# A change to a kernel

A Trainium2 kernel in raw Bass. Each change is traced through the code before it is run; then its result is given, and at the end why.

## The inputs

From the reference program:

~~~python
kernel_name = 'mk_rec_standalone_d1_rec_r8_6c65bb'
~~~

The reference program's inputs, by name, type and shape:

~~~text
r_dense_x: float32 [512, 13]
r_cat_idx: int32 [512, 26]
L0_rec_emb_table: float32 [26, 12500, 128]
L0_rec_Wd1: float32 [13, 512]
L0_rec_bd1: float32 [512]
L0_rec_Wd2: float32 [512, 256]
L0_rec_bd2: float32 [256]
L0_rec_Wdf: float32 [256, 128]
L0_rec_bdf: float32 [128]
L0_rec_Wt1: float32 [479, 1024]
L0_rec_bt1: float32 [1024]
L0_rec_Wt2: float32 [1024, 1024]
L0_rec_bt2: float32 [1024]
L0_rec_Wt3: float32 [1024, 512]
L0_rec_bt3: float32 [512]
L0_rec_Wt4: float32 [512, 256]
L0_rec_bt4: float32 [256]
L0_rec_Wo: float32 [256, 1]
L0_rec_bo: float32 [1]
~~~

## The kernel

This version passes the check below. Lines that stand in the diff are not repeated here, as marked.

~~~python
import concourse.bass as bass
from concourse import mybir
from contextlib import ExitStack
F32 = mybir.dt.float32
F32R = mybir.dt.float32r
I32 = mybir.dt.int32
U32 = mybir.dt.uint32
ALU = mybir.AluOpType
ACT = mybir.ActivationFunctionType
P = 128
N_CAT, N_CONT, E, VOCAB = 26, 13, 128, 12500
BATCH = 512
TILES = BATCH // P
BOT = [N_CONT, 512, 256, E]
NZ = N_CAT + 1
HALF = NZ // 2
PAIRS = NZ * HALF
PAIR_CHUNKS = 3
IC = NZ // PAIR_CHUNKS
PC = IC * HALF
TOP = [PAIRS + E, 1024, 1024, 512, 256]
M1, M2, M3 = (n // P for n in TOP[1:4])
# ... lines 23 to 35 stand in the diff
for _name, _n in (("bd1", 4), ("bd2", 2), ("bdf", 1), ("bt1", M1), ("bt2", M2), ("bt3", M3), ("bo", 1)):
    COLS[_name] = _at
    _at += _n
N_SMALL = _at
def at_least(engine, sem, n):
    if n > 0:
        engine.wait_ge(sem, n)
def build(nc, x_t, cat_idx, emb, small, rows4, wd1, wd2, wdf, wt1, wt2, wt3, wt4, out):
    ctx = ExitStack()
    with ctx:
        def sb(name, shape, dt=F32, where=ctx):
            return where.enter_context(nc.sbuf_tensor(name, shape, dt))
        def pb(name, shape, dt=F32):
            return ctx.enter_context(nc.psum_tensor(name, shape, dt))
        def sem(name):
# ... lines 51 to 67 stand in the diff
        ident = sb("ident", [P, P])
        row_of = sb("row_of", [P, TILES, N_CAT], I32)
        act = sb("act", [P, 4, P])
        a3 = sb("a3", [P, M3, P])
        logits = sb("logits", [P, TILES])
# ... lines 73 to 88 stand in the diff
        a2l = sb("a2l", [P, M2, P], F32R)
        xc = act[:].rearrange("p a b -> p (a b)")[0:N_CONT, :]
# ... lines 91 to 103 stand in the diff
        idx_in = sem("idx_in")
        bottom_in = sem("bottom_in")
# ... lines 106 to 120 stand in the diff
        pre_out = sem("pre_out")
# ... lines 122 to 133 stand in the diff
        l1_ready = sem("l1_ready")
        l1_out = sem("l1_out")
        a1_hi = sem("a1_hi")
        a2_hi = sem("a2_hi")
        a_lo = sem("a_lo")
        l2_ready = sem("l2_ready")
        l3_ready = sem("l3_ready")
        raw_ready = sem("raw_ready")
        turned = sem("turned")
        relu_act = sem("relu_act")
        relu_dve = sem("relu_dve")
        a3_ready = sem("a3_ready")
        l4_ready = sem("l4_ready")
        z4_ready = sem("z4_ready")
# ... lines 148 to 168 stand in the diff
            sp.dma_start(idx[:], cat_idx.rearrange("(t p) c -> p t c", p=P)).then_inc(idx_in, 16)
            sp.dma_start(wd1_sb[:], wd1).then_inc(bottom_in, 16)
            sp.dma_start(xc[:], x_t).then_inc(bottom_in, 16)
            sp.dma_start(sm[:], small).then_inc(small_in, 16)
# ... lines 173 to 202 stand in the diff
            sp.wait_ge(out_done, 16 * TILES)
        @block.gpsimd
        def _(pool):
            pool.iota(base[:], pattern=[[0, TILES], [VOCAB, N_CAT]], base=0, channel_multiplier=0).then_inc(base_made, 1)
            pool.memset(ident[:], 0.0).then_inc(ident_made, 1)
            pool.wait_ge(ident_made, 1)
            pool.affine_select(out=ident[:], in_=ident[:], compare_op=ALU.not_equal, fill=1.0, base=0,
# ... lines 210 to 224 stand in the diff
                pe.wait_ge(bottom_in, 32)
                n = 0
                for m in range(4):
                    at_least(pe, bot_out, n - 1)
                    pe.matmul(mp[:, n % 2, :], wd1_sb[:, m * P:(m + 1) * P], xc[:], start=True, stop=True).then_inc(bot_ready, 1)
                    n += 1
                pe.wait_ge(wd2_in, 32)
                for m in range(2):
                    at_least(pe, bot_out, n - 1)
                    for k in range(4):
                        if m == 0:
                            pe.wait_ge(bot_out, k + 1)
                        last = pe.matmul(mp[:, n % 2, :], wd2_sb[:, k, m * P:(m + 1) * P], h1[:, k, :], start=(k == 0), stop=(k == 3))
                    last.then_inc(bot_ready, 1)
                    n += 1
                for k in range(2):
                    pe.wait_ge(bot_out, 4 + k + 1)
                    last = pe.matmul(mp[:, n % 2, :], wdf_sb[:, k, :], h2[:, k, :], start=(k == 0), stop=(k == 1))
                last.then_inc(bot_ready, 1)
            def dense_products(m):
                if m == 0:
                    pe.wait_ge(bot_out, 7)
                elif m >= 2:
                    pe.wait_ge(pre_out, m - 1)
                pe.matmul(mp[:, (m + 1) % 2, :], w1d[:, m * P:(m + 1) * P], dense_t[:], start=True, stop=True).then_inc(pre_ready, 1)
# ... lines 250 to 279 stand in the diff
                last.then_inc(pairs_ready, 1)
            def layer_1(t, m):
                if m == 0:
                    pe.wait_ge(xt_ready, t + 1)
                if m == 4 and t == 0:
                    pe.wait_ge(pre_out, M1)
                if m >= 5:
                    pe.wait_ge(l1_out, M1 * t + m - 4)
                for k in range(PAIR_CHUNKS):
                    last = pe.matmul(l1_bank(m), w1[0:PC, k, m * P:(m + 1) * P], xt[0:PC, k, :], start=(k == 0), stop=(k == PAIR_CHUNKS - 1))
                last.then_inc(l1_ready, 1)
            def product(o, ah, al, wh, wl, k, n, cols, between):
                pe.matmul(o, al[:, k, :], wh[:, k, cols], start=(k == 0), stop=False)
                between()
                pe.matmul(o, ah[:, k, :], wl[:, k, cols], start=False, stop=False)
                between()
                last = pe.matmul(o, ah[:, k, :], wh[:, k, cols], start=False, stop=(k == n - 1))
                if k < n - 1:
                    between()
                return last
            def turn(t, h):
                pe.wait_ge(raw_ready, 3 * t + h + 1)
                if h == 1:
                    pe.wait_ge(relu_act, 4 * t + 2)
                    pe.wait_ge(relu_dve, 4 * t + 2)
                for c in range(4):
                    o = tp[:, c // 2, (c % 2) * P:(c % 2 + 1) * P] if h < 2 else tp[:, 1, c * P:(c + 1) * P]
# ... lines 307 to 321 stand in the diff
                        at_least(pe, z4_ready, t)
                    for k in range(M1):
                        if h == 0 and k % 2 == 0:
# ... lines 325 to 340 stand in the diff
                    last = product(mp[:, 0, :], a2h, a2l, w3h, w3l, k, M2, slice(0, TOP[3]), lambda: None)
                last.then_inc(l3_ready, 1)
            def layer_4(t):
                if t == 0:
                    pe.wait_ge(w4_in, 16)
                for k in range(M3):
                    pe.wait_ge(a3_ready, M3 * t + k + 1)
                    last = pe.matmul(mp[:, 1, 0:TOP[4]], a3[:, k, :], w4[:, k, :], start=(k == 0), stop=(k == M3 - 1))
# ... lines 349 to 367 stand in the diff
                        turn(t - 1, 2)
                    if t >= 1 and m == 5:
# ... lines 370 to 388 stand in the diff
                sc.activation(dst, mp[:, n % 2, :], ACT.Relu, bias=bias(name, m)).then_inc(bot_out, 1)
# ... lines 390 to 404 stand in the diff
                for c in range(2):
                    sc.activation(act[:, c, :], tp[:, 0, c * P:(c + 1) * P], ACT.Relu, bias=bias("bt2", 4 * h + c)).then_inc(relu_act, 1)
            def copy_sums(t, h, bank, ready, n):
                sc.wait_ge(ready, n)
                sc.copy(raw[:, h % 2, :], mp[:, bank, :]).then_inc(raw_ready, 1)
            def relu_3(t):
                sc.wait_ge(turned, 3 * t + 3)
                for c in range(M3):
                    sc.activation(a3[:, c, :], tp[:, 1, c * P:(c + 1) * P], ACT.Relu, bias=bias("bt3", c)).then_inc(a3_ready, 1)
            def sigmoid(t):
                sc.wait_ge(logits_ready, t + 1)
                sc.activation(probs[:, t:t + 1], logits[:, t:t + 1], ACT.Sigmoid, bias=bias("bo", 0)).then_inc(probs_ready, 1)
# ... lines 417 to 448 stand in the diff
                    sc.wait_ge(l1_out, M1 * t + 2 * n + 2)
# ... lines 450 to 475 stand in the diff
        @block.vector
        def _(ve):
            ve.wait_ge(idx_in, 16)
            ve.tensor_scalar(idx_clip[:], idx[:], float(-VOCAB), float(VOCAB - 1), ALU.max, ALU.min).then_inc(idx_step, 1)
            ve.wait_ge(idx_step, 1)
            ve.tensor_scalar(idx_neg[:], idx_clip[:], 0.0, float(VOCAB), ALU.is_lt, ALU.mult).then_inc(idx_step, 1)
            ve.wait_ge(idx_step, 2)
            ve.tensor_tensor(idx[:], idx_clip[:], idx_neg[:], ALU.add).then_inc(idx_step, 1)
            ve.wait_ge(idx_step, 3)
# ... lines 485 to 514 stand in the diff
            def layer_1_out(t, m):
                ve.wait_ge(l1_ready, M1 * t + m + 1)
                at_least(ve, a_lo, 8 * t + m // 2 - 1)
                ve.tensor_tensor(act[:, m % 4, :], l1_bank(m), pre[:, m, t * P:(t + 1) * P], ALU.add).then_inc(l1_out, 1)
            def layer_1_lo(t, n):
                ve.wait_ge(a1_hi, 4 * t + n + 1)
                ve.scalar_tensor_tensor(out=a1l[:, 2 * n:2 * n + 2, :], in0=act[:, 2 * (n % 2):2 * (n % 2) + 2, :], scalar=0.0,
                                        in1=a1h[:, 2 * n:2 * n + 2, :].bitcast(F32), op0=ALU.max, op1=ALU.subtract).then_inc(a_lo, 1)
            def half_2(t, h):
                ve.wait_ge(turned, 3 * t + h + 1)
                ve.wait_ge(a_lo, 8 * t + 4 + 2 * h)
                for c in range(2):
                    ve.tensor_scalar(act[:, 2 + c, :], tp[:, 1, c * P:(c + 1) * P], bias("bt2", 4 * h + 2 + c), 0.0,
                                     ALU.add, ALU.max).then_inc(relu_dve, 1)
                for n, relus in ((0, relu_act), (1, relu_dve)):
                    k = 4 * h + 2 * n
                    ve.wait_ge(relus, 4 * t + 2 * h + 2)
                    ve.tensor_copy(a2h[:, k:k + 2, :], act[:, 2 * n:2 * n + 2, :]).then_inc(a2_hi, 1)
                    ve.wait_ge(a2_hi, 4 * t + 2 * h + n + 1)
                    ve.tensor_tensor(a2l[:, k:k + 2, :], act[:, 2 * n:2 * n + 2, :], a2h[:, k:k + 2, :].bitcast(F32), ALU.subtract).then_inc(a_lo, 1)
            def last_layers(t):
                ve.wait_ge(l4_ready, t + 1)
                ve.tensor_tensor(z4[:, 0, :], mp[:, 1, 0:TOP[4]], b4_wo[:, 0, :], ALU.add).then_inc(z4_ready, 1)
# ... lines 538 to 563 stand in the diff
                    if n < M1 // 2 - 1:
                        layer_1_out(t, 2 * n + 2)
                        layer_1_out(t, 2 * n + 3)
# ... lines 567 to 587 stand in the diff
    rows = []
    for i in range(NZ):
        for d in range(1, HALF + 1):
            lo, hi = sorted((i, (i + d) % NZ))
            rows.append(lo * (2 * NZ - lo - 1) // 2 + hi - lo - 1)
    return rows
def kernel(**inputs):
    import numpy as np
    import concourse.bacc as bacc
    from concourse.bass_utils import run_bass_kernel_spmd as run
    a = {k.replace("L0_rec_", ""): np.asarray(v) for k, v in inputs.items()}
    small = np.concatenate([np.broadcast_to(a[n], (P, 1)) if n == "bo" else a[n].reshape(-1, P).T for n in COLS], axis=1)
    order = pair_rows() + list(range(PAIRS, PAIRS + E))
    laid_out = {
        "x_t": a["r_dense_x"].T, "cat_idx": a["r_cat_idx"], "emb": a["emb_table"], "small": small,
        "rows4": np.concatenate([a["bt4"].reshape(1, -1), a["Wo"].reshape(1, -1)], axis=1), "wd1": a["Wd1"], "wd2": a["Wd2"], "wdf": a["Wdf"],
        "wt1": a["Wt1"][order], "wt2": a["Wt2"], "wt3": a["Wt3"], "wt4": a["Wt4"],
    }
    nc = bacc.Bacc("TRN2", target_bir_lowering=False, num_devices=1)
    arrays, args = {}, []
    for name, x in laid_out.items():
        x = np.ascontiguousarray(x)
        arrays[f"in_{name}"] = x
        args.append(nc.dram_tensor(f"in_{name}", x.shape, mybir.dt.from_np(x.dtype), kind="ExternalInput").ap())
    args.append(nc.dram_tensor("out_0", (BATCH, 1), F32, kind="ExternalOutput").ap())
    build(nc, *args)
    r = run(nc, [arrays], core_ids=[0])
    return r.results[0]["out_0"]
~~~

## The check

Each version is built for the chip and then run in the instruction-level simulator with its race detector on. The run must end, and the outputs must be finite and agree with the reference within bounds. A version can fail by a data race, a semaphore race, a deadlock, NaN or inf, wrong values, a read of memory that it has not written, or a refusal by the build. The simulator fills memory that was never written with NaN and refuses most reads of bytes that still belong to an earlier tile. The race detector takes semaphore waits and drains, with what follows from them, as order. Queue order serves between TensorE's matmuls and transposes, except in the row-tile case below; on another engine it does not order a compute instruction's write after an earlier compute instruction's read, whatever the distance. It also counts as data races, when nothing orders them, two engines on one PSUM bank and 32-partition quadrant, reads included; two matmuls from different row tiles of one tiling mode into one bank and quadrant; and two Pool instructions in which different Q7 cores both read or both write the same 16 partitions, the cores being counted from each operand's start partition. A wait on an engine's compute instruction covers its earlier compute instructions. Most reads of SBUF or PSUM bytes last written under another tensor's name are refused, padding included.

## Change 1, to the kernel above

~~~diff
--- before.py
+++ after.py
@@ -23,13 +23,13 @@
 HALF2 = TOP[2] // 2
 Q = 4
 GROUPS = P // Q
-GRAM_M = 32 * (Q - 1) + NZ
-ROUND = 8
+NZE = NZ + NZ % 2
+GRAM_M = 32 * (Q - 1) + NZE
+ROUND = 4
 ROUNDS = GROUPS // ROUND
 ZG = 4
 Z_GROUPS = [(f, min(ZG, N_CAT - f)) for f in range(0, N_CAT, ZG)]
 NG = len(Z_GROUPS)
-FEATURE_SLOTS = 28
 SPLIT_LOADS = M1 + M2 // 2
 COLS = {}
 _at = 0
@@ -51,17 +51,19 @@
             return ctx.enter_context(nc.semaphore(name))
         w1 = sb("w1", [P, PAIR_CHUNKS, TOP[1]])
         w2h = sb("w2h", [P, M1, TOP[2]], F32R)
+        w3h = sb("w3h", [P, M2, TOP[3]], F32R)
+        with ExitStack() as whole:
+            w2 = sb("w2", [P, M1, TOP[2]], where=whole)
+            w3 = sb("w3", [P, M2, TOP[3]], where=whole)
         w2l = sb("w2l", [P, M1, TOP[2]], F32R)
-        w3h = sb("w3h", [P, M2, TOP[3]], F32R)
         w3l = sb("w3l", [P, M2, TOP[3]], F32R)
         w4 = sb("w4", [P, M3, TOP[4]])
         sm = sb("sm", [P, N_SMALL])
         b4_wo = sb("b4_wo", [P, 2, TOP[4]])
-        rows = [sb(f"rows{h}", [P, N_CAT, E]) for h in range(2)]
-        zt = sb("zt", [P, GROUPS, Q, 32])
+        rows = sb("rows", [P, N_CAT, E])
+        zt = sb("zt", [P, GROUPS, 2, Q, 32], F32R)
         s_ij = sb("s_ij", [P, NZ, GROUPS])
-        xb = sb("xb", [P, NZ + HALF, 32])
-        xp = sb("xp", [P, NZ, HALF])
+        raw = sb("raw", [P, 2, HALF2])
         xt = sb("xt", [P, PAIR_CHUNKS, P])
         dense_t = sb("dense_t", [P, BATCH])
         pre = sb("pre", [P, M1, BATCH])
@@ -73,16 +75,18 @@
         probs = sb("probs", [P, TILES])
         table_warm = sb("table_warm", [P, 1])
         with ExitStack() as start:
-            w1d = sb("w1d", [P, TOP[1]], where=start)
-            wd2_sb = sb("wd2_sb", [P, 4, BOT[2]], where=start)
             with ExitStack() as first:
                 wdf_sb = sb("wdf_sb", [P, 2, BOT[3]], where=first)
                 idx = sb("idx", [P, TILES, N_CAT], I32, where=first)
                 idx_clip = sb("idx_clip", [P, TILES, N_CAT], I32, where=first)
                 idx_neg = sb("idx_neg", [P, TILES, N_CAT], I32, where=first)
                 base = sb("base", [P, TILES, N_CAT], I32, where=first)
-            stage_a = sb("stage_a", [P, 1024], where=start)
-            stage_b = sb("stage_b", [P, 1024], where=start)
+            xb = sb("xb", [P, NZ + HALF, 32], where=start)
+            xw = sb("xw", [P, HALF, 2, HALF], where=start)
+            xp = sb("xp", [P, NZ, HALF], where=start)
+            sb("gap", [P, 2 * M1 * P - 32 * (NZ + HALF) - 2 * HALF * HALF - PAIRS], where=start)
+            w1d = sb("w1d", [P, TOP[1]], where=start)
+            wd2_sb = sb("wd2_sb", [P, 4, BOT[2]], where=start)
         a1h = sb("a1h", [P, M1, P], F32R)
         a1l = sb("a1l", [P, M1, P], F32R)
         a2h = sb("a2h", [P, M2, P], F32R)
@@ -91,13 +95,7 @@
         wd1_sb = a3[:].rearrange("p a b -> p (a b)")[0:N_CONT, :]
         h1 = pre[:, 0:4, :]
         h2 = pre[:, 4:6, :]
-        raw = xb[:].rearrange("p j i -> p (j i)")[:, 0:2 * HALF2].rearrange("p (h n) -> p h n", h=2)
         z4 = s_ij[:].rearrange("p j g -> p (j g)")[:, 0:2 * TOP[4]].rearrange("p (h n) -> p h n", h=2)
-        slots = [rows[1][:, 8 * i:8 * i + 8, :].rearrange("p f e -> p (f e)") for i in range(3)]
-        slots += [pre[:, 6:8, :].rearrange("p m n -> p (m n)"), stage_a[:], stage_b[:]]
-        SLOT = [0, 1, 2, 3, 0, 1, 2, 3, 5, 4, 5, 4]
-        IN_ROWS = 7
-        before = [max([j for j in range(n) if SLOT[j] == SLOT[n]], default=-1) for n in range(SPLIT_LOADS)]
         tp = pb("tp", [P, 2, 512])
         gp = pb("gp", [P, 4, 512])
         mp = pb("mp", [P, 2, 512])
@@ -106,15 +104,15 @@
         small_in = sem("small_in")
         wd2_in = sem("wd2_in")
         w1d_in = sem("w1d_in")
-        w1_in = sem("w1_in")
+        w1_in = [sem(f"w1_in{c}") for c in range(PAIR_CHUNKS)]
         w4_in = sem("w4_in")
         rows4_in = sem("rows4_in")
-        slot_in = [sem(f"slot_in{i}") for i in range(len(slots))]
+        w_in = [sem(f"w_in{n}") for n in range(SPLIT_LOADS)]
         base_made = sem("base_made")
         ident_made = sem("ident_made")
         zeroed = sem("zeroed")
         idx_step = sem("idx_step")
-        gathered = [[sem(f"gathered{h}_{g}") for g in range(NG)] for h in range(2)]
+        gathered = [sem(f"gathered{g}") for g in range(NG)]
         bot_ready = sem("bot_ready")
         bot_out = sem("bot_out")
         pre_ready = sem("pre_ready")
@@ -122,12 +120,13 @@
         w_hi = sem("w_hi")
         w_lo = sem("w_lo")
         ft_ready = sem("ft_ready")
-        zt_act = sem("zt_act")
-        zt_dve = sem("zt_dve")
+        zt_hi = sem("zt_hi")
+        zt_lo = sem("zt_lo")
         gram_ready = sem("gram_ready")
-        ex_act = sem("ex_act")
-        ex_dve = sem("ex_dve")
+        ex_half = sem("ex_half")
+        ex_done = sem("ex_done")
         xb_ready = sem("xb_ready")
+        xw_ready = sem("xw_ready")
         xp_ready = sem("xp_ready")
         pairs_ready = sem("pairs_ready")
         xt_ready = sem("xt_ready")
@@ -148,21 +147,31 @@
         logits_ready = sem("logits_ready")
         probs_ready = sem("probs_ready")
         out_done = sem("out_done")
-        def w_part(w2, w3, n):
-            return w2[:, n, :] if n < M1 else w3[:, 2 * (n - M1):2 * (n - M1) + 2, :].rearrange("p k n -> p (k n)")
         def bias(name, m):
             return sm[:, COLS[name] + m:COLS[name] + m + 1]
         def l1_bank(m):
             return gp[:, m % 5, 0:P] if m % 5 < 4 else mp[:, 0, 0:P]
-        def extract(copy, r, q):
-            b = 2 * (r % 2)
-            src = gp[32 * q:32 * q + NZ, b:b + 2, 0:4 * Q * NZ].rearrange("p k (g c) -> p k g c", g=4)[:, :, :, NZ * q:NZ * (q + 1)]
-            dst = s_ij[32 * q:32 * q + NZ, :, ROUND * r:ROUND * (r + 1)].rearrange("p j (k g) -> p k g j", k=2)
-            return copy(dst, src)
-        def evacuate_features(copy, g):
+        def blocks(a, r, q):
+            b, n = 2 * (r % 2), 2 * Q * NZE
+            pairs = gp[32 * q:32 * q + NZ, b:b + 2, 0:2 * n].rearrange("p k (g c) -> p k g c", g=2)
+            return pairs[:, :, :, NZE * (Q * a + q):NZE * (Q * a + q) + NZ]
+        def sums(r, q):
+            return s_ij[32 * q:32 * q + NZ, :, ROUND * r:ROUND * (r + 1)].rearrange("p j (k g) -> p k g j", k=2)
+        def zt_features(part, g):
             f0, nf = Z_GROUPS[g]
-            return copy(zt[:, :, :, f0:f0 + nf].rearrange("p g q f -> p f q g"),
-                        gp[:, g % 4, 0:nf * P].rearrange("p (f q g) -> p f q g", f=nf, q=Q))
+            return zt[:, :, part, :, f0:f0 + nf].rearrange("p g q f -> p f q g")
+        def transposed(g):
+            nf = Z_GROUPS[g][1]
+            return gp[:, g % 4, 0:nf * P].rearrange("p (f q g) -> p f q g", f=nf, q=Q)
+        def zt_dense(part):
+            return zt[:, :, part, :, N_CAT].rearrange("p g q -> p q g")
+        def dense(t):
+            return dense_t[:, t * P:(t + 1) * P].rearrange("p (q g) -> p q g", q=Q)
+        def split_weights(n):
+            if n < M1:
+                return [w[:, n, :] for w in (w2, w2h, w2l)]
+            k = 2 * (n - M1)
+            return [w[:, k:k + 2, :].rearrange("p k n -> p (k n)") for w in (w3, w3h, w3l)]
         block = ctx.enter_context(nc.Block())
         @block.sync
         def _(sp):
@@ -173,30 +182,32 @@
             sp.dma_start(wd2_sb[:], wd2.rearrange("(k p) n -> p k n", p=P)).then_inc(wd2_in, 16)
             sp.dma_start(wdf_sb[:], wdf.rearrange("(k p) n -> p k n", p=P)).then_inc(wd2_in, 16)
             def load_to_split(n):
-                at_least(sp, w_lo, before[n] + 1)
-                if n == SLOT.index(4):
-                    sp.wait_ge(bot_out, 7)
-                    sp.wait_ge(idx_step, 4)
-                dst = slots[SLOT[n]]
+                dst = split_weights(n)[0]
                 if n < M1:
                     src = wt2[n * P:(n + 1) * P, :]
                 else:
                     k = 2 * (n - M1)
                     src = wt3[k * P:(k + 2) * P, :].rearrange("(k p) n -> p k n", p=P)
                     dst = dst.rearrange("p (k n) -> p k n", k=2)
-                sp.dma_start(dst, src).then_inc(slot_in[SLOT[n]], 16)
-            for n in range(4):
-                load_to_split(n)
+                sp.dma_start(dst, src).then_inc(w_in[n], 16)
+            load_to_split(0)
             sp.dma_start(w1d[:], wt1[PAIRS:PAIRS + E, :]).then_inc(w1d_in, 16)
-            for n in range(4, M1):
+            for n in range(1, M1):
+                if n >= 3:
+                    sp.wait_ge(w_in[n - 2], 16)
                 load_to_split(n)
             for c in range(PAIR_CHUNKS):
-                sp.dma_start(w1[0:PC, c, :], wt1[c * PC:(c + 1) * PC, :]).then_inc(w1_in, 16)
+                if c < 2:
+                    sp.wait_ge(w_in[M1 - 2 + c], 16)
+                else:
+                    sp.wait_ge(w1_in[0], 16)
+                sp.dma_start(w1[0:PC, c, :], wt1[c * PC:(c + 1) * PC, :]).then_inc(w1_in[c], 16)
+            sp.wait_ge(gathered[NG - 1], 16 * Z_GROUPS[NG - 1][1])
+            for n in range(M1, SPLIT_LOADS):
+                load_to_split(n)
             sp.dma_start(w4[:], wt4.rearrange("(k p) n -> p k n", p=P)).then_inc(w4_in, 16)
             sp.dma_start(b4_wo[:].rearrange("p a n -> p (a n)"),
                          bass.AP(tensor=rows4.tensor, offset=rows4.offset, ap=[[0, P], [1, 2 * TOP[4]]])).then_inc(rows4_in, 16)
-            for n in range(M1, SPLIT_LOADS):
-                load_to_split(n)
             for t in range(TILES):
                 sp.wait_ge(probs_ready, t + 1)
                 sp.dma_start(out[t * P:(t + 1) * P, :], probs[:, t:t + 1]).then_inc(out_done, 16)
@@ -210,15 +221,14 @@
                                pattern=[[-1, P]], channel_multiplier=1).then_inc(ident_made, 1)
             pool.wait_ge(idx_step, 4)
             for t in range(TILES):
-                if t == 1:
-                    pool.wait_ge(w_lo, IN_ROWS)
-                at_least(pool, ft_ready, NG * (t - 1))
                 for g, (f0, nf) in enumerate(Z_GROUPS):
+                    if t >= 1:
+                        pool.wait_ge(ft_ready, NG * (t - 1) + g + 1)
                     for f in range(f0, f0 + nf):
                         pool.indirect_dma_start(
-                            out=rows[t % 2][:, f, :], out_offset=None, in_=emb.rearrange("c v e -> (c v) e"),
+                            out=rows[:, f, :], out_offset=None, in_=emb.rearrange("c v e -> (c v) e"),
                             in_offset=bass.IndirectOffsetOnAxis(ap=row_of[:, t, f:f + 1].bitcast(U32), axis=0),
-                        ).then_inc(gathered[t % 2][g], 16)
+                        ).then_inc(gathered[g], 16)
         @block.tensor
         def _(pe):
             def bottom():
@@ -250,30 +260,28 @@
             def transpose_feature(t, f):
                 g, n = f // ZG, f % ZG
                 if n == 0:
-                    pe.wait_ge(gathered[t % 2][g], 16 * Z_GROUPS[g][1] * (t // 2 + 1))
-                    if g >= 4 and g % 2 == 0:
-                        pe.wait_ge(zt_act, 4 * t + g // 2 - 1)
-                    elif g >= 4:
-                        pe.wait_ge(zt_dve, 4 * t + g // 2)
-                    elif g == 0 and t >= 1:
-                        pe.wait_ge(l1_out, M1 * t)
-                feature = pe.transpose(gp[:, g % 4, n * P:(n + 1) * P], rows[t % 2][:, f, :], ident[:])
+                    pe.wait_ge(gathered[g], 16 * Z_GROUPS[g][1] * (t + 1))
+                    if g >= 4:
+                        pe.wait_ge(zt_lo, (1 + NG) * t + 1 + g - 3)
+                    elif t >= 1:
+                        pe.wait_ge(l1_out, M1 * (t - 1) + min(6 + g, M1))
+                feature = pe.transpose(gp[:, g % 4, n * P:(n + 1) * P], rows[:, f, :], ident[:])
                 if n == Z_GROUPS[g][1] - 1:
                     feature.then_inc(ft_ready, 1)
-            def gram(t, r):
-                if r == 0:
-                    pe.wait_ge(zt_act, 4 * t + 4)
-                    pe.wait_ge(zt_dve, 4 * t + 4)
-                if r >= 2:
-                    pe.wait_ge(ex_act, ROUNDS * t + r - 1)
-                    pe.wait_ge(ex_dve, ROUNDS * t + r - 1)
-                for k in range(ROUND):
-                    g = ROUND * r + k
-                    last = pe.matmul(gp[0:GRAM_M, 2 * (r % 2) + k // 4, Q * NZ * (k % 4):Q * NZ * (k % 4 + 1)],
-                                     zt[:, g, :, :].rearrange("p q f -> p (q f)")[:, 0:GRAM_M], zt[:, g, :, 0:NZ], start=True, stop=True)
-                last.then_inc(gram_ready, 1)
+            def gram(t, g):
+                r, k = g // ROUND, g % ROUND
+                if g == 0:
+                    pe.wait_ge(zt_lo, (1 + NG) * (t + 1))
+                if k == 0 and r >= 2:
+                    pe.wait_ge(ex_done, ROUNDS * t + r - 1)
+                n = 2 * Q * NZE
+                last = pe.matmul(gp[0:GRAM_M, 2 * (r % 2) + k // 2, n * (k % 2):n * (k % 2 + 1)],
+                                 zt[:, g, 0, :, :].rearrange("p q f -> p (q f)")[:, 0:GRAM_M], zt[:, g, :, :, 0:NZE], start=True, stop=True)
+                if k == ROUND - 1:
+                    last.then_inc(gram_ready, 1)
             def transpose_pairs(t):
-                pe.wait_ge(xp_ready, t + 1)
+                pe.wait_ge(xp_ready, 2 * (t + 1))
+                at_least(pe, relu_act, 4 * t)
                 for c in range(PAIR_CHUNKS):
                     src = xp[:, IC * c:IC * (c + 1), :].rearrange("p i d -> p (i d)")
                     last = pe.transpose(tp[0:PC, 0, c * P:(c + 1) * P], src, ident[:])
@@ -307,15 +315,17 @@
                     last = pe.transpose(o, raw[:, h % 2, c * P:(c + 1) * P], ident[:])
                 last.then_inc(turned, 1)
             def layer_2(t):
-                done = [0]
-                def next_feature():
-                    done[0] += 1
-                    f = done[0] * N_CAT // FEATURE_SLOTS
-                    if t + 1 < TILES and f <= N_CAT and f > (done[0] - 1) * N_CAT // FEATURE_SLOTS:
-                        transpose_feature(t + 1, f - 1)
                 if t == 0:
                     pe.wait_ge(w_lo, M1)
-                for h in range(2):
+                for h, step, steps, first_slot in ((0, transpose_feature, N_CAT, 3), (1, gram, GROUPS, 5)):
+                    slots = 3 * M1 - 1 - first_slot
+                    done = [0]
+                    def next_steps():
+                        done[0] += 1
+                        n = done[0] - first_slot
+                        if n >= 1 and t + 1 < TILES:
+                            for s in range((n - 1) * steps // slots, n * steps // slots):
+                                step(t + 1, s)
                     if h == 0:
                         pe.wait_ge(l1_out, M1 * t + 5)
                     else:
@@ -325,16 +335,15 @@
                             pe.wait_ge(a_lo, 8 * t + k // 2 + 1)
                         if h == 1 and k == 4:
                             turn(t, 0)
-                        last = product(mp[:, h, :], a1h, a1l, w2h, w2l, k, M1, slice(h * HALF2, (h + 1) * HALF2),
-                                       next_feature if h == 1 or k >= 6 else lambda: None)
+                        last = product(mp[:, h, :], a1h, a1l, w2h, w2l, k, M1, slice(h * HALF2, (h + 1) * HALF2), next_steps)
                     last.then_inc(l2_ready, 1)
             def layer_3(t):
                 if t == 0:
                     pe.wait_ge(w_lo, SPLIT_LOADS)
                 for k in range(M2):
-                    if k == 1 and t + 1 == TILES:
+                    if k == 2:
                         turn(t, 1)
-                    if k == 6 and t + 1 < TILES:
+                    if k == 7 and t + 1 < TILES:
                         transpose_pairs(t + 1)
                     if k % 2 == 0:
                         pe.wait_ge(a_lo, 8 * t + 4 + k // 2 + 1)
@@ -349,19 +358,20 @@
                 last.then_inc(l4_ready, 1)
             bottom()
             pe.wait_ge(ident_made, 2)
+            pe.wait_ge(w1d_in, 16)
             for f in range(4 * ZG):
                 transpose_feature(0, f)
-            pe.wait_ge(w1d_in, 16)
             for m in range(4):
                 dense_products(m)
             for f in range(4 * ZG, N_CAT):
                 transpose_feature(0, f)
-            for r in range(ROUNDS):
-                gram(0, r)
-            for m in range(4, M1):
-                dense_products(m)
+            for g in range(GROUPS):
+                gram(0, g)
+                if g % ROUND == ROUND - 1 and g // ROUND % 2:
+                    dense_products(4 + g // ROUND // 2)
             transpose_pairs(0)
-            pe.wait_ge(w1_in, 48)
+            for c in range(PAIR_CHUNKS):
+                pe.wait_ge(w1_in[c], 16)
             for t in range(TILES):
                 for m in range(M1):
                     if t >= 1 and m == 2:
@@ -370,19 +380,15 @@
                         layer_4(t - 1)
                     layer_1(t, m)
                 layer_2(t)
-                if t + 1 < TILES:
-                    for r in range(ROUNDS):
-                        if r == 1:
-                            turn(t, 1)
-                        gram(t + 1, r)
                 layer_3(t)
             turn(TILES - 1, 2)
             layer_4(TILES - 1)
         @block.scalar
         def _(sc):
             def split_hi(n):
-                sc.wait_ge(slot_in[SLOT[n]], 16 * (SLOT[:n + 1].count(SLOT[n])))
-                sc.copy(w_part(w2h, w3h, n), slots[SLOT[n]]).then_inc(w_hi, 1)
+                weights, high, _ = split_weights(n)
+                sc.wait_ge(w_in[n], 16)
+                sc.copy(high, weights).then_inc(w_hi, 1)
             def bottom_out(n):
                 name, m, dst = (("bd1", n, h1[:, n, :]) if n < 4 else ("bd2", n - 4, h2[:, n - 4, :]) if n < 6 else ("bdf", 0, dense_t[:]))
                 sc.wait_ge(bot_ready, n + 1)
@@ -390,15 +396,24 @@
             def dense_products_out(m):
                 sc.wait_ge(pre_ready, m + 1)
                 sc.activation(pre[:, m, :], mp[:, (m + 1) % 2, :], ACT.Identity, bias=bias("bt1", m)).then_inc(pre_out, 1)
+            def dense_feature(t):
+                sc.wait_ge(bot_out, 7)
+                at_least(sc, gram_ready, ROUNDS * t)
+                sc.copy(zt_dense(0), dense(t)).then_inc(zt_hi, 1)
             def features(t, g):
                 sc.wait_ge(ft_ready, NG * t + g + 1)
-                evacuate_features(sc.copy, g).then_inc(zt_act, 1)
+                sc.copy(zt_features(0, g), transposed(g)).then_inc(zt_hi, 1)
             def gram(t, r):
                 if r == 0:
                     at_least(sc, xb_ready, 2 * t)
+                    at_least(sc, logits_ready, t - 1)
                 sc.wait_ge(gram_ready, ROUNDS * t + r + 1)
-                extract(sc.copy, r, 0)
-                extract(sc.copy, r, 1).then_inc(ex_act, 1)
+                for q in range(Q):
+                    sc.activation(sums(r, q), blocks(0, r, q), ACT.Copy, scale=0.5).then_inc(ex_half, 1)
+            def wrap_columns(t):
+                sc.wait_ge(xb_ready, 2 * t + 1)
+                sc.copy(xw[:, :, 0, :], xb[:, NZ - HALF:NZ, NZ - HALF:NZ])
+                sc.copy(xw[:, :, 1, :], xb[:, NZ - HALF:NZ, 0:HALF]).then_inc(xw_ready, 1)
             def relu_half(t, h):
                 sc.wait_ge(turned, 3 * t + h + 1)
                 sc.wait_ge(a_lo, 8 * t + 4 + 2 * h)
@@ -417,32 +432,33 @@
             sc.wait_ge(ident_made, 2)
             sc.activation(table_warm[:], ident[:, 0:1], ACT.Relu)
             sc.wait_ge(small_in, 16)
-            for n in range(4):
+            for n in range(5):
                 bottom_out(n)
             split_hi(0)
+            bottom_out(5)
             split_hi(1)
-            bottom_out(4)
+            bottom_out(6)
+            dense_feature(0)
             split_hi(2)
+            features(0, 0)
             split_hi(3)
-            bottom_out(5)
+            features(0, 1)
             split_hi(4)
-            bottom_out(6)
+            features(0, 2)
             split_hi(5)
-            sc.wait_ge(zeroed, 2)
-            features(0, 0)
-            features(0, 2)
+            features(0, 3)
             for m in range(4):
                 dense_products_out(m)
                 if m % 2:
                     split_hi(6 + m // 2)
-            features(0, 4)
-            features(0, 6)
+            for g in range(4, NG):
+                features(0, g)
+            sc.wait_ge(zeroed, 1)
             for r in range(ROUNDS):
                 gram(0, r)
-                if r < 2:
-                    split_hi(M1 + r)
-            for m in range(4, M1):
-                dense_products_out(m)
+                if r % 2 == 1:
+                    dense_products_out(4 + r // 2)
+            wrap_columns(0)
             for t in range(TILES):
                 more = t + 1 < TILES
                 for n in range(M1 // 2):
@@ -450,26 +466,25 @@
                     sc.activation(a1h[:, 2 * n:2 * n + 2, :], act[:, 2 * (n % 2):2 * (n % 2) + 2, :], ACT.Relu).then_inc(a1_hi, 1)
                     if t >= 1 and n == 0:
                         relu_3(t - 1)
-                    if t == 0 and n < 2:
-                        split_hi(M1 + 2 + n)
+                if more:
+                    dense_feature(t + 1)
                 if t >= 1:
                     sigmoid(t - 1)
                 if more:
-                    features(t + 1, 0)
+                    for g in range(NG):
+                        features(t + 1, g)
+                        if t == 0 and g < SPLIT_LOADS - M1:
+                            split_hi(M1 + g)
                 copy_sums(t, 0, 0, l2_ready, 2 * t + 1)
-                if more:
-                    features(t + 1, 2)
-                relu_half(t, 0)
-                if more:
-                    features(t + 1, 4)
-                    features(t + 1, 6)
+                for r in range(ROUNDS):
+                    if r == 3:
+                        relu_half(t, 0)
+                    if more:
+                        gram(t + 1, r)
                 copy_sums(t, 1, 1, l2_ready, 2 * t + 2)
-                if more:
-                    gram(t + 1, 0)
                 relu_half(t, 1)
                 if more:
-                    for r in range(1, ROUNDS):
-                        gram(t + 1, r)
+                    wrap_columns(t + 1)
                 copy_sums(t, 2, 0, l3_ready, t + 1)
             relu_3(TILES - 1)
             sigmoid(TILES - 1)
@@ -485,30 +500,37 @@
             ve.wait_ge(base_made, 1)
             ve.tensor_tensor(row_of[:], idx[:], base[:], ALU.add).then_inc(idx_step, 1)
             ve.memset(s_ij[:], 0.0).then_inc(zeroed, 1)
-            ve.memset(zt[:, :, :, NZ:32], 0.0).then_inc(zeroed, 1)
+            ve.memset(zt[:, :, :, :, NZ:32].bitcast(F32), 0.0).then_inc(zeroed, 1)
             def split_lo(n):
+                weights, high, low = split_weights(n)
                 ve.wait_ge(w_hi, n + 1)
-                ve.tensor_tensor(w_part(w2l, w3l, n), slots[SLOT[n]], w_part(w2h, w3h, n).bitcast(F32), ALU.subtract).then_inc(w_lo, 1)
+                ve.tensor_tensor(low, weights, high.bitcast(F32), ALU.subtract).then_inc(w_lo, 1)
             def dense_feature(t):
-                at_least(ve, gram_ready, ROUNDS * t)
-                ve.tensor_copy(zt[:, :, :, N_CAT].rearrange("p g q -> p q g"),
-                               dense_t[:, t * P:(t + 1) * P].rearrange("p (q g) -> p q g", q=Q)).then_inc(zt_dve, 1)
+                ve.wait_ge(zt_hi, (1 + NG) * t + 1)
+                ve.tensor_tensor(zt_dense(1), dense(t), zt_dense(0).bitcast(F32), ALU.subtract).then_inc(zt_lo, 1)
             def features(t, g):
-                ve.wait_ge(ft_ready, NG * t + g + 1)
-                evacuate_features(ve.tensor_copy, g).then_inc(zt_dve, 1)
+                ve.wait_ge(zt_hi, (1 + NG) * t + g + 2)
+                ve.tensor_tensor(zt_features(1, g), transposed(g), zt_features(0, g).bitcast(F32), ALU.subtract).then_inc(zt_lo, 1)
             def gram(t, r):
                 ve.wait_ge(gram_ready, ROUNDS * t + r + 1)
-                extract(ve.tensor_copy, r, 2)
-                extract(ve.tensor_copy, r, 3).then_inc(ex_dve, 1)
+                for q in range(Q):
+                    ve.wait_ge(ex_half, Q * (ROUNDS * t + r) + q + 1)
+                    last = ve.tensor_tensor(sums(r, q), sums(r, q), blocks(1, r, q), ALU.add)
+                last.then_inc(ex_done, 1)
+            def turn_rows(t):
+                at_least(ve, l2_ready, 2 * t)
+                ve.wait_ge(ex_done, ROUNDS * (t + 1))
+                ve.transpose(xb[:, 0:NZ, :].rearrange("p j i -> p (j i)"), s_ij[:].rearrange("p j g -> p (j g)")).then_inc(xb_ready, 1)
             def gather_pairs(t):
-                ve.wait_ge(ex_act, ROUNDS * (t + 1))
-                ve.wait_ge(ex_dve, ROUNDS * (t + 1))
-                ve.transpose(xb[:, 0:NZ, :].rearrange("p j i -> p (j i)"), s_ij[:].rearrange("p j g -> p (j g)")).then_inc(xb_ready, 1)
                 ve.transpose(xb[:, NZ:NZ + HALF, :].rearrange("p j i -> p (j i)"), s_ij[:, 0:HALF, :].rearrange("p j g -> p (j g)")).then_inc(xb_ready, 1)
                 ve.wait_ge(xb_ready, 2 * (t + 1))
-                flat = xb[:].rearrange("p j i -> p (j i)")
-                diagonals = bass.AP(tensor=flat.tensor, offset=flat.offset + 32, ap=[list(flat.ap[0]), [33, NZ], [32, HALF]])
-                ve.tensor_copy(xp[:], diagonals).then_inc(xp_ready, 1)
+                def diagonals(x, at, n, row, step):
+                    flat = x[:].rearrange("p a b -> p (a b)") if x is xb else x[:].rearrange("p a b c -> p (a b c)")
+                    return bass.AP(tensor=flat.tensor, offset=flat.offset + at, ap=[list(flat.ap[0]), [row, n], [step, HALF]])
+                n = NZ - HALF
+                ve.tensor_tensor(xp[:, 0:n, :], diagonals(xb, 32, n, 33, 32), diagonals(xb, 1, n, 33, 1), ALU.add).then_inc(xp_ready, 1)
+                ve.wait_ge(xw_ready, t + 1)
+                ve.tensor_tensor(xp[:, n:NZ, :], diagonals(xb, 33 * n + 32, HALF, 33, 32), diagonals(xw, 1, HALF, 2 * HALF + 1, 1), ALU.add).then_inc(xp_ready, 1)
             def pairs_out(t):
                 ve.wait_ge(pairs_ready, t + 1)
                 ve.tensor_copy(xt[0:PC, :, :], tp[0:PC, 0, 0:PAIR_CHUNKS * P].rearrange("p (c b) -> p c b", c=PAIR_CHUNKS)).then_inc(xt_ready, 1)
@@ -538,26 +560,25 @@
                 ve.wait_ge(z4_ready, t + 1)
                 ve.scalar_tensor_tensor(out=z4[:, 1, :], in0=z4[:, 0, :], scalar=0.0, in1=b4_wo[:, 1, :], op0=ALU.max,
                                         op1=ALU.mult, accum_out=logits[:, t:t + 1]).then_inc(logits_ready, 1)
-            for n in range(6):
-                split_lo(n)
+            split_lo(0)
+            split_lo(1)
             ve.wait_ge(bot_out, 7)
             dense_feature(0)
-            features(0, 1)
-            features(0, 3)
+            for g in range(4):
+                split_lo(2 + g)
+                features(0, g)
             split_lo(6)
             split_lo(7)
-            features(0, 5)
+            for g in range(4, NG):
+                features(0, g)
             for r in range(ROUNDS):
                 gram(0, r)
-                if r < 2:
-                    split_lo(M1 + r)
+            turn_rows(0)
             gather_pairs(0)
             ve.wait_ge(rows4_in, 16)
             for t in range(TILES):
                 more = t + 1 < TILES
                 pairs_out(t)
-                if more:
-                    dense_feature(t + 1)
                 layer_1_out(t, 0)
                 layer_1_out(t, 1)
                 for n in range(M1 // 2):
@@ -567,21 +588,21 @@
                     layer_1_lo(t, n)
                     if t >= 1 and n == 1:
                         last_layers(t - 1)
-                if t == 0:
-                    for n in range(M1 + 2, SPLIT_LOADS):
-                        split_lo(n)
-                    ve.wait_ge(w_lo, SPLIT_LOADS)
                 if more:
-                    features(t + 1, 1)
-                    features(t + 1, 3)
-                half_2(t, 0)
+                    dense_feature(t + 1)
+                    for g in range(NG):
+                        features(t + 1, g)
+                        if t == 0 and g < SPLIT_LOADS - M1:
+                            split_lo(M1 + g)
+                for r in range(ROUNDS):
+                    if r == 3:
+                        half_2(t, 0)
+                    if more:
+                        gram(t + 1, r)
                 if more:
-                    features(t + 1, 5)
-                    gram(t + 1, 0)
+                    turn_rows(t + 1)
                 half_2(t, 1)
                 if more:
-                    for r in range(1, ROUNDS):
-                        gram(t + 1, r)
                     gather_pairs(t + 1)
             last_layers(TILES - 1)
 def pair_rows():
~~~

### Trace

1. Hunks in order.
   - Constants: NZE=28, GRAM_M=124, ROUND=4, ROUNDS=8.
   - Layout: w2/w3 lie in a closed stack under w2l/w3l. There is one `rows`, `zt` gains a high/low axis in F32R, and `raw` is its own tensor. `xb`, `xw`, `xp`, `gap` go into the start region under a1h/a1l.
   - Semaphores: per-load w_in, w1_in, gathered[g], zt_hi/zt_lo, ex_half/ex_done, xw_ready.
   - Helpers: blocks, sums, zt_*, split_weights.
   - SP: load order and pacing waits.
   - Pool: a per-group ft_ready wait.
   - PE: gram per group inside layer_2; turn at k==2, pairs at k==7.
   - ACT: high parts, half sums, wrap_columns.
   - DVE: low parts, in-place sums, symmetrised pairs.

2. Does SBUF still fit? In bytes per partition: w1 12288, w2h 32768, w3h 16384, w2l 32768, w3l 16384, w4 4096, sm 112, b4_wo 2048 make 116848. rows 13312, zt 32768, s_ij 3456, raw 4096, xt 1536, dense_t 2048, pre 16384 bring 190448. ident 512, row_of 416, act 2048, a3 2048, logits/probs/table_warm 36 bring 195508. The a1/a2 region of 16384 ends at 211892. The Trainium skill's SBUF page leaves about 208 KiB, some 212,800 bytes; about 900 bytes remain, more than small rounding takes.

3. Does the w2/w2l alias hurt? w2 is 32 KiB, w3 16 KiB; w2l and w3l are allocated next with the same sizes, so element matches element. `ve.tensor_tensor(low, weights, high.bitcast(F32), ALU.subtract)` rewrites each element in place at its own address. DMA n writes under the name w2, ACT reads w2 after `w_in[n]`, and DVE reads it after w_hi n+1. PE reads only w2l, after w_lo. No part of w2 is read after its low part replaced it.

4. Start region: xb 1280 floats, xw 338, xp 351, gap 79, total 2048, exactly a1h+a1l. Is xb written while layer 2 still reads a1h? turn_rows(t+1) has `at_least(ve, l2_ready, 2 * t)` with argument t+1: both halves of layer 2(t) have ended. wrap_columns follows xb_ready, so inherits that. The reverse: ACT writes a1h(t) after l1_out, which follows l1_ready, xt_ready, pairs_ready and hence the PE reads of xp, and behind those xp_ready and xw_ready. Every element of xb, xw and xp is rewritten each tile, so no byte is read under the a1 name. For tile 0, idx, base and wdf lie under xb; their last readers precede the transposes, gram_ready and ex_done.

5. Gram shape. Each matmul gives 2·4·28=224 columns; `n * (k % 2)` ends at 448 of 512, so two groups share a bank and ROUND=4 fills two banks. Each is start=True with nothing accumulated, so clearing the bank's bits harms nothing. Are all read columns written? Columns 27..31 come from the `zt[:, :, :, :, NZ:32].bitcast(F32)` memset, 0..25 from features, 26 from dense. The memset precedes DVE's zt_lo increments that PE awaits. Its F32 view feeds an F32R matmul; the Trainium skill does not say the build minds, and zero has nothing to round.

6. ACT and DVE both read the same gp banks: collision? DVE for q waits `Q * (ROUNDS * t + r) + q + 1`, so ACT is then at quadrant q+1 or in the other bank pair. The PSUM page lets different quadrants of one bank run together. Round r+2 on PE waits `ex_done >= ROUNDS*t + r + 1`, so round r is fully read. During features, DVE follows zt_hi and PE's group g+4 follows zt_lo 8t+g+2; each bank has one user.

7. Values. ACT stores 0.5·hi·hi and DVE adds hi·lo; xp adds S[i,j]+S[j,i], giving hi·hi + hi·lo + lo·hi. Indices: `diagonals(xb, 1, 14, 33, 1)` reads row i, column i+1+d, at most 13+1+12=26. For i=14+r, xw row r holds columns 14..26 then 0..12; offset 27r+1+d is column slot r+1+d, at most 25. The other operand ends at 33·26+32+384=1274, below 1280.

8. s_ij and its alias z4. ACT gram(t+1,0) waits xb_ready 2(t+1) and logits_ready t, so both transposes of tile t and last_layers(t-1) are past. DVE's z4 write comes after its own `ve.wait_ge(xb_ready, 2 * (t + 1))`. ACT then DVE on sums are ordered by ex_half, and ex_done orders turn_rows.

9. zt reuse: dense_feature(t) waits gram_ready 8t, so PE has ended with the old zt; DVE's earlier reads of the high part precede zt_lo, which PE awaited. rows reuse: Pool waits ft_ready 7(t-1)+g+1, set by the group's last transpose. gathered[g] therefore cannot receive tile t increments before PE's wait was met.

10. gp after layer 1: transposes of tile t wait `M1*(t-1)+min(6+g, M1)`. Bank 0 was last used by m=5 (count 6), bank 1 by m=6, bank 2 by m=7, bank 3 by m=3. All are covered.

11. Deadlock, layer_2(t), h=1: 23 between calls, 18 slots for 32 groups. At k=4, 12 calls have passed, n=7, 7·32//18=12 groups: rounds 0..2. Round 2 needs ex_done of round 0, which ACT and DVE reach before their r==3 halves. turn(t,0) then needs raw_ready 3t+1, copied earlier. Both engines run relu_half/half_2(t,0), then gram 3. PE round 5 needs ex_done of round 3, available after that turn. In h=0, transposes need zt_lo, and DVE reaches dense_feature(t+1) without layer 2. In the prologue, PE dense_products(5) after round 3 needs pre_out 4, which ACT gives after gram(0,1).

12. Layer 3: turn(t,1) at k=2 needs relu counts 4t+2, both given by the r==3 halves; k=2 needs a_lo 8t+6, given by half_2(t,0); k=4 needs half_2(t,1), which follows turn(t,1) and turn_rows(t+1), whose l2_ready and ex_done are already due. At k=7, transpose_pairs(t+1) waits relu_act 4(t+1), so tp bank 0 is free, and xp_ready 2(t+2). gather_pairs needs xw_ready, and wrap_columns needs only turn_rows. No cycle remains. The removed `w_lo` waits guarded staging slots that no longer exist; raw[:,0] is rewritten after l3_ready, behind turn(t,0) on PE.

13. No fault found. The riskiest new access is xb/xw/xp over a1h/a1l, closed by `at_least(ve, l2_ready, 2 * t)`; the F32 memset of the F32R tile is the remaining build uncertainty. The forecast is that the version passes.

Verdict before the run: it passes the check (chance of passing: 80 in 100).

### Result

The version passed the check.

## Why change 1 passed

A near version failed with a semaphore race:

~~~text
SemaphoreRace: SP (I-77) waits for semaphore $105 w1_in >= 16, which can be met by SP (I-73) (incremented it to 16) and also by SP (I-75) (incremented it to 32): on hardware the wait may pass after either.
~~~

From that version to this one:

~~~diff
--- before.py
+++ after.py
@@ -105,5 +105,5 @@
         wd2_in = sem("wd2_in")
         w1d_in = sem("w1d_in")
-        w1_in = sem("w1_in")
+        w1_in = [sem(f"w1_in{c}") for c in range(PAIR_CHUNKS)]
         w4_in = sem("w4_in")
         rows4_in = sem("rows4_in")
@@ -201,6 +201,6 @@
                     sp.wait_ge(w_in[M1 - 2 + c], 16)
                 else:
-                    sp.wait_ge(w1_in, 16)
-                sp.dma_start(w1[0:PC, c, :], wt1[c * PC:(c + 1) * PC, :]).then_inc(w1_in, 16)
+                    sp.wait_ge(w1_in[0], 16)
+                sp.dma_start(w1[0:PC, c, :], wt1[c * PC:(c + 1) * PC, :]).then_inc(w1_in[c], 16)
             sp.wait_ge(gathered[NG - 1], 16 * Z_GROUPS[NG - 1][1])
             for n in range(M1, SPLIT_LOADS):
@@ -371,5 +371,6 @@
                     dense_products(4 + g // ROUND // 2)
             transpose_pairs(0)
-            pe.wait_ge(w1_in, 48)
+            for c in range(PAIR_CHUNKS):
+                pe.wait_ge(w1_in[c], 16)
             for t in range(TILES):
                 for m in range(M1):
~~~

The place most exposed is SP's load pacing. Several weight loads are in flight at once, and SP waits on one of them before it issues another. With c = 2, `sp.wait_ge(w1_in[0], 16)` has a semaphore that only the c = 0 load increments, so 16 means that load alone. The w2 and w3 loads follow the same rule through `w_in[n]`.

The near version put all three loads on one `w1_in`. Its wait for 16 came after the c = 0 and c = 1 loads were issued. The message says so: I-77 waits for 16, which I-73 (to 16) or I-75 (to 32) can meet. The deciding rule is the check's: an increment that a wait does not count must be ordered after the wait or after the increments that it counts, and the c = 1 load's is ordered after neither. The Trainium skill's DMA page gives the hardware ground: a load's engines finish independently, so two loads sharing a semaphore can fill the count early, and it asks for one semaphore per in-flight slot.

PE's old wait for 48 needed all three loads. The message does not blame it; it is now three waits for 16.

In the near version the early pass would likely only have loosened pacing on a chip, since load 2 writes its own part of `w1` (not run).

Memory reuse also holds: `xb` and `xw` overlay `a1h` and `a1l`, ordered by `at_least(ve, l2_ready, 2 * t)`.

The trace in hindsight. The forecast was right. Steps 4, 8, 11 and 12 carry it for memory reuse and ordering. Step 1 lists "per-load w_in, w1_in" and "pacing waits", but no later step tests SP's new pacing waits, so the fault of the near version was never ruled out.

Step 11 is false where it says "needs pre_out 4, which ACT gives after gram(0,1)". The fourth increment comes from `dense_products_out(3)`, in the loop before `features(0, 4)`. After `gram(0, 1)` ACT runs `dense_products_out(4)`, the fifth. The conclusion of no cycle stands.

Step 6 is too narrow where it says "ACT is then at quadrant q+1 or in the other bank pair". ACT's loop over `q` has no wait on DVE, so ACT may be at any later quadrant of the round. It is never at DVE's quadrant of that bank, so the conclusion stands.

The pass settles two doubts for this build: the roughly 900 bytes left in step 2, and the F32 memset of the F32R tile in step 5.

To carry over. When a change makes a queue wait for one of several DMAs in flight, check that each increment the wait does not count is ordered after the wait or after the increments it counts; here each such load got its own semaphore.
